# Two-layer decoder with windowed self-attention, cross-attention, recurrent mixer and routed experts

A Trainium2 kernel in Tile, and a series of changes to it. Each change is traced through the code, then its result is given.

The kernel handles 32 batches as 16 pairs, in groups of one or two pairs. Python generators wrapped in `Thread` (`pres`, `main` and the post stages) are stepped alternately by an estimate of tensor-engine time, so their instructions interleave in code order. Each context of 1500 rows is loaded as 125 partitions of 12 chunks into `cxN`, transposed into `cxT` for the first layer's scores, and stored in the DRAM tile `memT`. The second layer reloads it as `amT` for scores and uses `amN` for values, with queries and then results held in three `qo` buffers. Matmuls run on the tensor engine and are evacuated from PSUM by the vector and scalar engines; the semaphores come from Tile's tracking of reads and writes on each tile.

## The inputs

The reference program's inputs, by name, type and shape:

~~~text
x: float32 [32, 56, 128]
ctx_1024: float32 [32, 1500, 128]
L0_attn_wq: float32 [128, 128]
L0_attn_bq: float32 [128]
L0_attn_wk: float32 [128, 128]
L0_attn_bk: float32 [128]
L0_attn_wv: float32 [128, 128]
L0_attn_bv: float32 [128]
L0_attn_wo: float32 [128, 128]
L0_attn_bo: float32 [128]
L0_xattn_Wk: float32 [128, 128]
L0_xattn_Wv: float32 [128, 128]
L0_xattn_bv: float32 [128]
L0_xattn_Wq: float32 [128, 128]
L0_xattn_bq: float32 [128]
L0_xattn_Wo: float32 [128, 128]
L0_xattn_bo: float32 [128]
L0_ffn_w_up: float32 [8, 512, 128]
L0_ffn_w_down: float32 [8, 128, 512]
L0_ffn_b_up: float32 [8, 512]
L0_ffn_b_down: float32 [8, 128]
L0_ffn_w_router: float32 [8, 128]
L1_attn_ln_g: float32 [128]
L1_attn_ln_b: float32 [128]
L1_attn_mix_w: float32 [128, 1, 3]
L1_attn_mix_b: float32 [128]
L1_attn_Wi: float32 [128, 128]
L1_attn_bi: float32 [128]
L1_attn_Wsin: float32 [128, 32]
L1_attn_bsin: float32 [32]
L1_attn_Wd: float32 [128, 32]
L1_attn_bd: float32 [32]
L1_attn_Wsel: float32 [128, 32]
L1_attn_bsel: float32 [32]
L1_attn_Wso: float32 [32, 128]
L1_attn_bso: float32 [128]
L1_attn_Wg: float32 [128, 128]
L1_attn_bg: float32 [128]
L1_attn_Wout: float32 [128, 128]
L1_attn_bout: float32 [128]
L1_xattn_ln_gamma: float32 [128]
L1_xattn_ln_beta: float32 [128]
L1_xattn_w_q: float32 [128, 1024]
L1_xattn_w_kv: float32 [128, 2048]
L1_xattn_w_out: float32 [1024, 128]
L1_xattn_b_out: float32 [128]
L1_xattn_gate: float32 [1]
L1_ffn_shared_gate: float32 [256, 128]
L1_ffn_shared_up: float32 [256, 128]
L1_ffn_shared_down: float32 [128, 256]
L1_ffn_gate_w: float32 [8, 128, 256]
L1_ffn_up_w: float32 [8, 128, 256]
L1_ffn_down_w: float32 [8, 256, 128]
L1_ffn_router_w: float32 [8, 128]
L1_ffn_routing_bias: float32 [8]
~~~

## The kernel

This version passes the check below. Parts that the changes do not touch are left out, as marked.

~~~python
import math
from contextlib import ExitStack
import concourse.bass as bass
import concourse.tile as tile
from concourse import mybir
from concourse.masks import make_identity
from concourse._compat import with_exitstack
F32 = mybir.dt.float32
AF = mybir.ActivationFunctionType
ALU = mybir.AluOpType
AX = mybir.AxisListType
B, S, D, SK = 32, 56, 128, 1500
TP = 2 * S
NPAIR = B // 2
NJ = 2
G = 2 * NJ
T = NJ * TP
GROUPS = [[0], [1]] + [[p, p + 1] for p in range(2, NPAIR, 2)]
NG = len(GROUPS)
H0, DH0, WIN = 16, 8, 32
H1, DH1 = 16, 64
E = 8
U0, U1 = 512, 256
SD = 32
PK, CK = 125, 12
PSPLIT = 112
NS, CS = 3, 4
EPS = 1e-5
NEG = -1.0e30
SQ = [
    "wq0", "wk0", "wv0", "wo0", "xq0", "xk0", "xv0", "xo0", "wi1", "wg1", "wout1",
]
C_SIN = len(SQ) * D
C_DEC = C_SIN + SD
C_SEL = C_DEC + SD
C_R0 = C_SEL + SD
C_R1 = C_R0 + E
N_SQ = C_R1 + E
VEC = [
# ... lines 40 to 42 left out
C_BUP = len(VEC)
N_VEC = C_BUP + E * U0 // D
SVEC = ["bsin1", "bdec1", "bsel1"]
ROW = ["bo0", "xbo0", "bout1", "xbo1"]
C_RB = len(ROW) * D
C_GATE = C_RB + E
N_ROW = C_GATE + 1
CYCLE = 1 / 2400
MATMUL_MIN, TRANSPOSE = 0.23, 0.145
PRE_US, POST_US, PAIR_US = 74.0, 31.0, 80.5
PROJECT_US = 3.6
BLOCKS = ((0, 512), (512, 384))
@with_exitstack
def decoder_kernel(
    ctx: ExitStack,
    tc: tile.TileContext,
# ... lines 59 to 74 left out
):
    nc = tc.nc
    PSUM = bass.MemoryType.PSUM
    P = 128
    NQ = H1 * S
    const = ctx.enter_context(tc.tile_pool(name="const", bufs=1))
    p_s = ctx.enter_context(tc.tile_pool(name="p_s", bufs=3, space=PSUM))
    p_v = ctx.enter_context(tc.tile_pool(name="p_v", bufs=2, space=PSUM))
    p_t = ctx.enter_context(tc.tile_pool(name="p_t", bufs=1, space=PSUM))
    p_f = ctx.enter_context(tc.tile_pool(name="p_f", bufs=2, space=PSUM))
    dram = ctx.enter_context(tc.tile_pool(name="dram", bufs=1, space=bass.MemoryType.DRAM))
    place = {"aside": None}
    def bank(pool, tag):
        if pool is p_f and place["aside"]:
            pool, tag = p_s, "s"
        return pool.tile([P, 512], F32, tag=tag, name=tag)
    class Aside:
        def __init__(self, parts, thread):
            self.parts, self.thread = [[t, 0] for t in parts], thread
            self.slots, self.turn = {}, {}
        def tile(self, shape, tag, bufs):
            n = math.prod(shape[1:])
            if tag not in self.slots:
                self.slots[tag], self.turn[tag] = [], 0
                for _ in range(bufs):
                    part = next(p for p in self.parts if p[1] + n <= p[0].shape[1])
                    assert part is not self.parts[-1] or self.thread.over
                    self.slots[tag].append(part[0][:, part[1] : part[1] + n])
                    part[1] += n
            t = self.slots[tag][self.turn[tag]]
            self.turn[tag] = (self.turn[tag] + 1) % len(self.slots[tag])
            t = t[: shape[0]]
            if len(shape) == 3:
                t = t.rearrange("p (a b) -> p a b", a=shape[1])
            return t
    class Shelf:
        def __init__(self, name, bufs):
            self.pool, self.bufs = ctx.enter_context(tc.tile_pool(name=name, bufs=bufs)), bufs
        def tile(self, shape, dtype, tag, name, bufs=None):
            if place["aside"]:
                return place["aside"].tile(shape, tag, bufs or self.bufs)
            return self.pool.tile(shape, dtype, tag=tag, name=name, bufs=bufs or self.bufs)
    clock = {"pe": 0.0}
    def mm(ps, lhsT, rhs, start=True, stop=True):
        nc.tensor.matmul(ps, lhsT=lhsT, rhs=rhs, start=start, stop=stop)
        n = math.prod(rhs.shape[1:])
        k, m = lhsT.shape[0], math.prod(lhsT.shape[1:])
        part = 0.5 if k <= 32 else 0.25 if m <= 32 else 0.5 if m <= 64 else 1.0
        clock["pe"] += part * max(4 * n * CYCLE + 0.016, MATMUL_MIN)
    def tr(ps, in_):
        k = in_.shape[0]
        nc.tensor.transpose(ps, in_, ident[:k, :k])
        clock["pe"] += TRANSPOSE
    ident = const.tile([P, P], F32, name="ident")
    make_identity(nc, ident)
    sq = const.tile([P, N_SQ], F32, name="sq")
    nc.sync.dma_start(sq[:, : 4 * D], sq_w[:, : 4 * D])
    vec = const.tile([P, N_VEC], F32, name="vec")
    nc.sync.dma_start(vec, vecs)
    row = const.tile([P, N_ROW], F32, name="row")
    nc.sync.dma_start(row, rows.to_broadcast([P, N_ROW]))
    svec = const.tile([SD, len(SVEC)], F32, name="svec")
    nc.sync.dma_start(svec, svecs)
    wso = const.tile([SD, D], F32, name="wso")
    nc.sync.dma_start(wso, wso1)
    bdn = const.tile([E, D], F32, name="bdn")
    nc.sync.dma_start(bdn, bdn0)
    w_sh = const.tile([P, 3 * U1], F32, name="w_sh")
    m1 = const.tile([P, H1, D], F32, name="m1")
    n1 = const.tile([P, H1, D], F32, name="n1")
    cxN = [const.tile([PK, CK, D + 1], F32, name=f"cxN{i}") for i in range(2)]
    amN = [const.tile([PK, CK, D + 1], F32, name=f"amN{i}") for i in range(2)]
    amT = const.tile([P, CK * PK], F32, name="amT")
    for t in (*cxN, *amN):
        nc.gpsimd.memset(t[:, :, D : D + 1], 1.0)
    memT = [dram.tile([P, CK * PK], F32, tag=f"memT{b}", name=f"memT{b}") for b in range(B)]
    qo = [const.tile([P, 2, NQ], F32, name=f"qo{i}") for i in range(3)]
    qpad0 = const.tile([P, G, 64], F32, name="qpad")
    nc.gpsimd.memset(qpad0, 0.0)
    hp0 = const.tile([P, G, S + 2], F32, name="hp")
    nc.gpsimd.memset(hp0, 0.0)
    def load_context(t, b):
        rows_of = mem[b].rearrange("(p c) d -> p c d", p=PK)
        for lo, hi in ((0, PSPLIT), (PSPLIT, PK)):
            nc.sync.dma_start(t[lo:hi, :, :D], rows_of[lo:hi])
    def sqw(name):
        i = SQ.index(name)
        return sq[:, i * D : (i + 1) * D]
    def vcol(name):
        i = VEC.index(name)
        return vec[:, i : i + 1]
    def rowb(name):
        i = ROW.index(name)
        return row[:TP, i * D : (i + 1) * D]
    hmask = const.tile([P, H0], F32, name="hmask")
    nc.gpsimd.memset(hmask, 1.0)
    nc.gpsimd.affine_select(
        out=hmask, in_=hmask, compare_op=ALU.is_ge, fill=0.0, base=0,
        pattern=[[-DH0, H0]], channel_multiplier=1,
    )
    nc.gpsimd.affine_select(
        out=hmask, in_=hmask, compare_op=ALU.is_ge, fill=0.0, base=DH0 - 1,
        pattern=[[DH0, H0]], channel_multiplier=-1,
    )
    hmask4 = const.tile([P, 4], F32, name="hmask4")
    nc.vector.tensor_reduce(hmask4, hmask.rearrange("p (g r) -> p r g", g=4), AX.X, ALU.max)
    vmask = const.tile([P, 4, 32], F32, name="vmask")
    nc.gpsimd.memset(vmask, 1.0)
    for base, sign, op in ((0, 1, ALU.is_ge), (DH0 - 1, -1, ALU.is_ge)):
        nc.gpsimd.affine_select(
            out=vmask, in_=vmask, compare_op=op, fill=0.0, base=base,
            pattern=[[-sign * DH0, 4], [sign, 32]], channel_multiplier=0,
        )
    wmask = const.tile([TP, TP], F32, name="wmask")
    nc.gpsimd.memset(wmask, 0.0)
    for base, step, mult in ((WIN, -1, 1), (WIN, 1, -1)):
        nc.gpsimd.affine_select(
            out=wmask, in_=wmask, compare_op=ALU.is_ge, fill=NEG, base=base,
            pattern=[[step, TP]], channel_multiplier=mult,
        )
    nc.gpsimd.affine_select(
        out=wmask[:, :S], in_=wmask[:, :S], compare_op=ALU.is_ge, fill=NEG,
        base=S - 1, pattern=[[0, S]], channel_multiplier=-1,
    )
    nc.gpsimd.affine_select(
        out=wmask[:, S:], in_=wmask[:, S:], compare_op=ALU.is_ge, fill=NEG,
        base=-S, pattern=[[0, S]], channel_multiplier=1,
    )
    eid = const.tile([TP, NJ, E], F32, name="eid")
    nc.gpsimd.iota(
        eid, pattern=[[0, NJ], [1, E]], base=0, channel_multiplier=0,
        allow_small_or_imprecise_dtypes=True,
    )
    eid_far = const.tile([TP, NJ, E], F32, name="eid_far")
    nc.gpsimd.tensor_scalar(eid_far, eid, float(E), None, ALU.add)
    mhalf = const.tile([P, 1], F32, name="mhalf")
    nc.gpsimd.memset(mhalf, -0.5)
    tgate = const.tile([P, 1], F32, name="tgate")
    nc.scalar.activation(tgate, row[:, C_GATE : C_GATE + 1], AF.Tanh)
    gbias = const.tile([TP, D], F32, name="gbias")
    nc.gpsimd.tensor_scalar(gbias, rowb("xbo1"), tgate[:TP], None, ALU.mult)
    hbg = const.tile([P, 1], F32, name="hbg")
    nc.gpsimd.tensor_scalar(hbg, vcol("bg1"), 0.5, None, ALU.mult)
    hsv = const.tile([SD, len(SVEC)], F32, name="hsv")
    nc.gpsimd.tensor_scalar(hsv, svec, 0.5, None, ALU.mult)
    hwso = const.tile([SD, D], F32, name="hwso")
    nc.gpsimd.tensor_scalar(hwso, wso, 0.5, None, ALU.mult)
    def fold_heads(hw):
        for dst, a, b, sc in ((m1, 0, 1, DH1**-0.5), (n1, 2, 3, 1.0)):
            for q in range(2):
                for par in range(2):
                    ps = bank(p_v, "v")
                    r0 = par * DH1
                    for i in range(4):
                        mm(
                            ps[:, i * D : (i + 1) * D],
                            hw[r0 : r0 + DH1, a, 4 * q + i, :],
                            hw[r0 : r0 + DH1, b, 4 * q + i, :],
                        )
                    nc.vector.tensor_scalar_mul(
                        dst[:, 8 * q + par : 8 * q + 8 : 2, :],
                        ps.rearrange("p (h d) -> p h d", h=4), sc,
                    )
                    yield
    sbig = ctx.enter_context(tc.tile_pool(name="sbig", bufs=1))
    mid = Shelf("mid", 1)
    work = Shelf("work", 2)
    tiny = Shelf("tiny", 4)
    wst = ctx.enter_context(tc.tile_pool(name="wst", bufs=2))
    def here(tile, tag):
        return place["aside"].tile(tile.shape, tag, 1) if place["aside"] else tile
    def contexts_0():
        return amN if place["aside"] else cxN
    def wide_tile(tag, n=T, bufs=1):
        return work.tile([P, T], F32, tag=tag, name=tag, bufs=bufs)[:, :n]
    def tok_tile(tag, bufs=2):
        return work.tile([TP, D], F32, tag=tag, name=tag, bufs=bufs)
    def big_tile(i):
        return mid.tile([P, H0 * TP], F32, tag=f"big{i}", name=f"big{i}")
    def hidden_tile():
        return mid.tile([P, U0 // D, T], F32, tag="hT", name="hT", bufs=2)
    def pair(t, j):
        return t[:, j * TP : (j + 1) * TP]
    def linear(lhsT, rhs, n, m=P):
        ps = bank(p_f, "f")
        mm(ps[:m, :n], lhsT, rhs)
        return ps[:m, :n]
    def affine(out, in_, bias, scale=1.0):
        nc.scalar.activation(out, in_, AF.Identity, bias=bias, scale=scale)
    def transposed(tiles):
        ps = bank(p_f, "f")
        for j, t in enumerate(tiles):
            tr(pair(ps, j), t)
        return ps[:, : len(tiles) * TP]
    def to_features(tiles, tag):
        t = wide_tile(tag)[:, : len(tiles) * TP]
        nc.vector.tensor_copy(t, transposed(tiles))
        return t
    def moments(r):
        st = tiny.tile([TP, 6], F32, tag="st", name="st")
        nc.vector.bn_stats(st, r)
        mv = tiny.tile([TP, 2], F32, tag="mv", name="mv")
        nc.vector.bn_aggr(mv, st)
        return mv
    def scaled(r, mv, mul, add, tag, bufs=2):
        rs = tiny.tile([TP, 1], F32, tag="rs", name="rs")
        nc.gpsimd.tensor_scalar(rs, mv[:, 1:2], mul, add, ALU.mult, ALU.add)
        nc.gpsimd.tensor_tensor(rs, rs, mhalf[:TP], ALU.pow)
        y = tok_tile(tag, bufs)
        nc.vector.tensor_scalar(y, r, mv[:, 0:1], rs, ALU.subtract, ALU.mult)
        return y
    def normalize(r, tag, bufs=2):
        return scaled(r, moments(r), 1.0, EPS, tag, bufs)
    def normalize_twice(r, tag, bufs=2):
        mv = moments(r)
        h = scaled(r, mv, 1.0 + EPS, EPS * EPS, "h")
        return scaled(r, mv, 1.0, EPS, tag, bufs), h
    def plus(a, b, tag="r"):
        r = tok_tile(tag)
        nc.vector.tensor_tensor(r, a, b, ALU.add)
        return r
    def ahead(a, b, tag="res", bufs=2):
        r = tok_tile(tag, bufs)
        nc.gpsimd.tensor_tensor(r, a, b, ALU.add)
        return r
    obias = const.tile([TP, D], F32, name="obias")
    nc.vector.tensor_tensor(
        obias, linear(vcol("bv0").to_broadcast([P, TP]), sqw("wo0"), D, TP), rowb("bo0"), ALU.add
    )
    HOP, NORM, LOAD = 2.5, 6.0, 14.0
    def self_attention(xs):
        nj, nt = len(xs), len(xs) * TP
        xT = to_features(xs, "xT")
        res = [ahead(t, obias) for t in xs]
        yield HOP
        qT, kT, oT = wide_tile("qT0", nt), wide_tile("kT0", nt), wide_tile("oT0", nt)
        affine(qT, linear(sqw("wq0"), xT, nt), vcol("bq0"))
        yield 0
        affine(kT, linear(sqw("wk0"), xT, nt), vcol("bk0"))
        yield 0
        vs, kbs = [], []
        for j in range(nj):
            v = hidden_tile().rearrange("p u t -> p (u t)")[:TP, : H0 * 32]
            v = v.rearrange("p (h f) -> p h f", h=H0)
            nc.vector.tensor_tensor(
                v.rearrange("p (i r) f -> p i r f", i=4),
                linear(pair(xT, j), sqw("wv0"), D, TP)
                .rearrange("p (i f) -> p i f", i=4).unsqueeze(2).to_broadcast([TP, 4, 4, 32]),
                vmask[:TP].unsqueeze(1).to_broadcast([TP, 4, 4, 32]),
                ALU.mult,
            )
            kb = mid.tile([P, 4, TP], F32, tag="kb", name="kb", bufs=2)
            nc.gpsimd.tensor_tensor(
                kb,
                pair(kT, j).unsqueeze(1).to_broadcast([P, 4, TP]),
                hmask4.unsqueeze(2).to_broadcast([P, 4, TP]),
                ALU.mult,
            )
            vs.append(v)
            kbs.append(kb)
            yield HOP
        w = 4 * TP
        for j in range(nj):
            s = big_tile(0)[:TP]
            s3 = s.rearrange("p (h k) -> p h k", h=H0)
            mx = tiny.tile([TP, H0], F32, tag="mx16", name="mx16")
            for i0 in (0, 2):
                pss = []
                for i in (i0, i0 + 1):
                    r = slice(32 * i, 32 * i + 32)
                    ps = bank(p_f, "f")
                    mm(ps[:TP, :w], pair(qT, j)[r], kbs[j][r].rearrange("p h k -> p (h k)"))
                    pss.append(ps)
                for i, ps in zip((i0, i0 + 1), pss):
                    c = slice(4 * i, 4 * i + 4)
                    nc.vector.scalar_tensor_tensor(
                        s3[:, c, :],
                        ps[:TP, :w].rearrange("p (h k) -> p h k", h=4),
                        DH0**-0.5,
                        wmask.unsqueeze(1).to_broadcast([TP, 4, TP]),
                        ALU.mult, ALU.add,
                    )
                    nc.vector.tensor_reduce(mx[:, c], s3[:, c, :], AX.X, ALU.max)
                    nc.vector.tensor_tensor(
                        s3[:, c, :], s3[:, c, :],
                        mx[:, c].unsqueeze(2).to_broadcast([TP, 4, TP]), ALU.subtract,
                    )
                    nc.scalar.activation(
                        s[:, i * w : (i + 1) * w], s[:, i * w : (i + 1) * w], AF.Exp
                    )
                yield 0
            yield 2.5
            st = big_tile(1)[:TP]
            st3 = st.rearrange("p (h q) -> p h q", h=H0)
            for i in range(4):
                ps = bank(p_f, "f")
                for h in range(4):
                    tr(ps[:TP, h * TP : (h + 1) * TP], s3[:, 4 * i + h, :])
                nc.scalar.copy(st[:, i * w : (i + 1) * w], ps[:TP, :w])
                yield 0
            yield HOP
            pz = bank(p_f, "f")
            for r in range(4):
                for i in range(4):
                    mm(
                        pz[32 * i : 32 * i + 32, :TP], vmask[:TP, r, :], st3[:, 4 * i + r, :],
                        start=(r == 0), stop=(r == 3),
                    )
            po = bank(p_f, "f")
            for r in range(4):
                for i in range(4):
                    mm(
                        po[32 * i : 32 * i + 32, :TP], vs[j][:, 4 * i + r, :],
                        st3[:, 4 * i + r, :], start=(r == 0), stop=(r == 3),
                    )
            rz = work.tile([P, TP], F32, tag="o0", name="o0", bufs=1)
            nc.vector.reciprocal(rz, pz[:, :TP])
            nc.vector.tensor_tensor(pair(oT, j), po[:, :TP], rz, ALU.mult)
            yield HOP
        ys = []
        for j in range(nj):
            ys.append(normalize(plus(linear(pair(oT, j), sqw("wo0"), D, TP), res[j]), "y"))
            yield 0
        yield NORM
        return ys
    def load_x0(pp):
        cxN = contexts_0()
        for i in range(2):
            b = 2 * pp + i
            load_context(cxN[i], b)
    def cross_attention_0(xs, g):
        nj, nt, nb = len(xs), len(xs) * TP, 2 * len(xs)
        cxN, qpad = contexts_0(), here(qpad0, "qpad")[:, :nb]
        xT = to_features(xs, "xT")
        res = [ahead(t, rowb("xbo0")) for t in xs]
        yield HOP
        qp, oT, vT = wide_tile("qT0", nt), wide_tile("oT0", nt), wide_tile("kT0", nt)
        affine(qp, linear(sqw("xq0"), xT, nt), vcol("xbq0"))
        yield HOP
        nc.scalar.mul(
            qpad[:, :, :S],
            linear(sqw("xk0"), qp, nt).rearrange("p (b s) -> p b s", b=nb),
            1.0 / math.sqrt(D),
        )
        w = CS * PK
        for p in range(nj):
            cxT = [big_tile(i) for i in range(2)]
            for i in range(2):
                for k in range(NS):
                    ps = bank(p_f, "f")
                    for c in range(CS):
                        tr(ps[:, c * PK : (c + 1) * PK], cxN[i][:, k * CS + c, :D])
                    copy = nc.vector.tensor_copy if k == 1 else nc.scalar.copy
                    copy(cxT[i][:, k * w : (k + 1) * w], ps[:, :w])
                    yield 0
                nc.sync.dma_start(memT[2 * GROUPS[g][p] + i], cxT[i][:, : CK * PK])
            yield 0.4
            pr = cxT[0]
            mx = tiny.tile([P, NS], F32, tag="mx", name="mx")
            for k in range(NS):
                ps = bank(p_f, "f")
                for i in range(2):
                    mm(
                        ps[64 * i : 64 * i + 64, :w], qpad[:, 2 * p + i, :],
                        cxT[i][:, k * w : (k + 1) * w],
                    )
                nc.scalar.copy(pr[:, k * w : (k + 1) * w], ps[:, :w])
                nc.vector.tensor_reduce(
                    mx[:, k : k + 1], pr[:, k * w : (k + 1) * w], AX.X, ALU.max
                )
                yield 0
            nm = tiny.tile([P, 1], F32, tag="nm", name="nm")
            nc.vector.tensor_reduce(nm, mx, AX.X, ALU.max, negate=True)
            for k in range(NS):
                nc.scalar.activation(
                    pr[:, k * w : (k + 1) * w], pr[:, k * w : (k + 1) * w], AF.Exp, bias=nm
                )
            yield 5.0
            pt = cxT[1][:PK, : CK * P].rearrange("p (c q) -> p c q", c=CK)
            for k in range(NS):
                ps = bank(p_f, "f")
                for c in range(CS):
                    lo = (k * CS + c) * PK
                    tr(ps[:PK, c * P : (c + 1) * P], pr[:, lo : lo + PK])
                copy = nc.scalar.copy if k == 1 else nc.vector.tensor_copy
                copy(
                    pt[:, k * CS : (k + 1) * CS, :],
                    ps[:PK].rearrange("p (c q) -> p c q", c=CS),
                )
                yield 0
            yield 0.8
            po = bank(p_f, "f")
            for c in range(CK):
                for i in range(2):
                    mm(
                        po[64 * i : 64 * i + 64, : D + 1], pt[:, c, 64 * i : 64 * i + 64],
                        cxN[i][:, c, :], start=(c == 0), stop=(c == CK - 1),
                    )
            rz = tiny.tile([P, 1], F32, tag="rz", name="rz")
            nc.vector.reciprocal(rz, po[:, D : D + 1])
            o = work.tile([P, D], F32, tag="ao0", name="ao0")
            nc.scalar.activation(o, po[:, :D], AF.Copy, scale=rz)
            if p + 1 < nj:
                load_x0(GROUPS[g][p + 1])
            elif 1 < g < NG - 1:
                load_x0(GROUPS[g + 1][0])
            yield 2.5
            ps = bank(p_f, "f")
            tr(ps[:, :P], o)
            nc.vector.tensor_copy(
                pair(oT, p).rearrange("p (b s) -> p b s", b=2),
                ps[:, :P].rearrange("p (b s) -> p b s", b=2)[:, :, :S],
            )
            yield LOAD if p + 1 < nj else HOP
        affine(vT, linear(sqw("xv0"), oT, nt), vcol("xbv0"))
        yield HOP
        ys = []
        for j in range(nj):
            ys.append(normalize(plus(linear(pair(vT, j), sqw("xo0"), D, TP), res[j]), "y"))
            yield 0
        yield NORM
        return ys
    def top2(lg):
        nj = lg.shape[1]
        def col(tag):
            return tiny.tile([TP, nj], F32, tag=tag, name=tag, bufs=2)
        def all_(tag):
            return tiny.tile([TP, nj, E], F32, tag=tag, name=tag, bufs=2)
        def wide_of(c):
            return c.unsqueeze(2).to_broadcast([TP, nj, E])
# ... lines 505 to 521 left out
    def mix(picks, weights):
        nj = weights[0].shape[1]
        w = tiny.tile([TP, nj, E], F32, tag="wmix", name="wmix", bufs=2)
        t = tiny.tile([TP, nj, E], F32, tag="wtmp", name="wtmp", bufs=2)
        for dst, (_, hot), p in zip((w, t), picks, weights):
            nc.vector.tensor_tensor(dst, hot, p.unsqueeze(2).to_broadcast([TP, nj, E]), ALU.mult)
        nc.vector.tensor_tensor(w, w, t, ALU.add)
        return w
    def router(xT, c0, nj=NJ):
        ps = bank(p_f, "f")
        for j in range(nj):
            mm(ps[:TP, j * E : (j + 1) * E], pair(xT, j), sq[:, c0 : c0 + E])
        return ps[:TP, : nj * E].rearrange("p (j e) -> p j e", j=nj)
    def down(hT, w, nu, j):
        ps = bank(p_f, "f")
        for u in range(nu):
            mm(
                ps[:TP, :D], pair(hT[:, u, :], j), w[:, u * D : (u + 1) * D],
                start=(u == 0), stop=(u == nu - 1),
            )
        return ps[:TP, :D]
    def experts_0(xs):
        nj, nt = len(xs), len(xs) * TP
        nu = U0 // D
        def weights(e):
            wu = wst.tile([P, U0], F32, tag="w0", name="wu0", bufs=4)
            nc.sync.dma_start(wu, wup0[:, e * U0 : (e + 1) * U0])
            wd = wst.tile([P, U0], F32, tag="w0", name="wd0", bufs=4)
            nc.sync.dma_start(wd, wdn0[:, e * U0 : (e + 1) * U0])
            return wu, wd
# ... lines 552 to 554 left out
        lg = tiny.tile([TP, nj, E], F32, tag="lg", name="lg", bufs=2)
        nc.vector.tensor_copy(lg, router(xT, C_R0, nj))
        picks = top2(lg)
        p1 = tiny.tile([TP, nj], F32, tag="p1", name="p1", bufs=2)
        p2 = tiny.tile([TP, nj], F32, tag="p2", name="p2", bufs=2)
# ... lines 560 to 568 left out
        for e in range(E + 1):
# ... lines 570 to 582 left out
            if e == 0:
                wT = work.tile([E, T], F32, tag="wT", name="wT", bufs=1)[:, :nt]
# ... lines 585 to 623 left out
        def state_in(c0, scale, bias, i):
            t = small[:, i * nt : (i + 1) * nt]
            nc.scalar.activation(
                t, linear(sq[:, c0 : c0 + SD], mT, nt, SD), AF.Tanh, bias=bias[:, i : i + 1],
                scale=scale,
            )
            return t
# ... lines 631 to 665 left out
    def query_input(both, g):
        nt = len(both) * TP
        for pp, (t, _) in zip(GROUPS[g], both):
            res1[pp] = ahead(t, gbias, "res1", 4)
        hs = [h for _, h in both]
        xT = wide_tile("xT", nt)
        affine(xT, transposed(hs), vcol("xb1"), vcol("xg1"))
        return xT
# ... lines 674 to 692 left out
    def projected(pp):
        return pp < 0 or pp in done
    def experts_1(xs):
        nu, nj = U1 // D, len(xs)
        n = nj * TP
        def weights(e):
            t = wst.tile([P, 3 * U1], F32, tag="w1", name="w1", bufs=3)
            for i, w in enumerate((gate1, up1, down1)):
                nc.sync.dma_start(t[:, i * U1 : (i + 1) * U1], w[:, e * U1 : (e + 1) * U1])
            return t
        xT = to_features(xs, "pxT")
        yield HOP
        lg = tiny.tile([TP, nj, E], F32, tag="lg", name="lg", bufs=2)
# ... lines 706 to 713 left out
        p1 = tiny.tile([TP, nj], F32, tag="p1", name="p1", bufs=2)
        p2 = tiny.tile([TP, nj], F32, tag="p2", name="p2", bufs=2)
# ... lines 716 to 724 left out
        for e in range(E + 2):
            last = (ws, hT)
            if e <= E:
# ... lines 728 to 731 left out
                hT = mid.tile([P, nu, T], F32, tag="h1", name="h1", bufs=2)[:, :, :n]
# ... lines 733 to 737 left out
                th = mid.tile([P, nu * T], F32, tag="th", name="th")[:, : nu * n]
# ... lines 739 to 764 left out
    def load_x(g):
        xs = []
        for pp in GROUPS[g]:
            t = tok_tile("xin", 4)
            nc.sync.dma_start(t, x[pp * TP : (pp + 1) * TP, :])
            xs.append(t)
        return xs
    xin = {}
    def behind_experts(acc, g):
        xs = yield from recurrent_mixer([normalize_twice(a, "y") for a in acc])
        xT = query_input(xs, g)
        yield HOP
        yield from queries_1(xT, g)
    def pre(g):
        if g == 1:
            yield from behind_experts(early.pop("acc"), 1)
            return
        xs = xin.pop(g)
        if g + 1 < NG:
            xin[g + 1] = load_x(g + 1)
        xs = yield from self_attention(xs)
        xs = yield from cross_attention_0(xs, g)
        acc = yield from experts_0(xs)
        yield NORM
        yield from behind_experts(acc, g)
    early = {}
    def opening(g):
        xs = load_x(g)
        load_x0(GROUPS[g][0])
        yield 0
        xs = yield from self_attention(xs)
        xs = yield from cross_attention_0(xs, g)
        if g == 0:
            load_attended_T(0)
            acc = yield from experts_0(xs)
            early["weights"] = True
            yield from behind_experts(acc, g)
            return
        load_attended(0)
        while "weights" not in early:
            yield None
        acc = yield from experts_0(xs)
        while not leader.over:
            yield None
        place["aside"] = None
        early["acc"] = []
        for a in acc:
            t = tok_tile("acc")
            nc.gpsimd.tensor_copy(t, a)
            early["acc"].append(t)
    attended = set()
    def post(k):
        xs, t0 = [], k * T
        for pp in (2 * k, 2 * k + 1):
            while pp not in attended:
                yield None
            yield HOP
            ps = bank(p_f, "f")
            for h in range(H1):
                mm(
                    ps[:, :TP], n1[:, h, :], qo[pp % 3][:, :, h * S : (h + 1) * S],
                    start=(h == 0), stop=(h == H1 - 1),
                )
            yT = work.tile([P, TP], F32, tag="yT", name="yT")
            nc.vector.tensor_copy(yT, ps[:, :TP])
            done.add(pp)
            yield HOP
            ps = bank(p_f, "f")
            tr(ps[:TP, :D], yT)
            r = tok_tile("pr")
            nc.vector.scalar_tensor_tensor(
                r, ps[:TP, :D], tgate[:TP], res1.pop(pp), ALU.mult, ALU.add
            )
            xs.append(normalize(r, "py", 4))
            if pp % 2 == 0 and k + 1 < NPAIR // 2:
                continue
            yield NORM
            for y in (yield from experts_1(xs)):
                nc.sync.dma_start(out[t0 : t0 + TP, :], y)
                t0 += TP
            xs = []
    def attention():
# ... lines 847 to 850 left out
        for i in range(len(blocks) + 2):
            cur = None
            if i < len(blocks):
                b, q0, n = blocks[i]
                if q0 == 0:
                    if b % 2 == 0 and any(b // 2 == pairs[0] for pairs in GROUPS):
                        yield ("need", b // 2)
                s = sbig.tile([P, CK, n], F32, tag=f"s{n}", name=f"s{n}")[:PK]
                m = mid.tile([P, 2, 512], F32, tag="m", name="m")[:PK, :, :n]
                qT = qo[(b // 2) % 3][:, b % 2, q0 : q0 + n]
                cur = (b, q0, n, s)
                for c in range(CK):
                    ps = bank(p_s, "s")
                    mm(ps[:PK, :n], amT[:, c * PK : (c + 1) * PK], qT)
                    nc.scalar.copy(s[:, c, :], ps[:PK, :n])
                    if c % 2 == 1 and c > 1:
                        a = s[:, 0:2, :] if c == 3 else m
                        nc.vector.tensor_tensor(m, a, s[:, c - 1 : c + 1, :], ALU.max)
                    if c % 2 == 0 and tail:
                        tail.pop(0)()
                    if c == 9 and old is not None:
                        outputs(old)
                        old = None
# ... lines 874 to 876 left out
                if q0 and b + 1 < B:
                    load_attended_T(b + 1)
            elif old is not None:
                outputs(old)
                old = None
# ... lines 882 to 884 left out
            os = []
            nt = prev[2] // P if prev else 0
            for t in range(max(nt, 2)):
                if t < nt:
                    po = values(prev, t)
                    for k in range(3):
                        next(po)
                        if t == 1 and k == 1 and cur:
                            nb = spread(cur, nm)
                            tail = probabilities(cur, nb)
                            for f in tail[:1]:
                                f()
                            tail = tail[1:]
                        yield 0
                    os.append(next(po))
                elif t == 1 and cur:
                    yield 1.0
                    nb = spread(cur, nm)
                    tail = probabilities(cur, nb)
                if t == 0 and cur:
                    if not nt:
# ... lines 906 to 911 left out
            if cur and cur[1] == 0 and cur[0] + 1 < B:
                load_attended(cur[0] + 1)
            prev = cur
    def load_attended(b):
        load_context(amN[b % 2], b)
    def load_attended_T(b):
        nc.sync.dma_start(amT, memT[b])
    def maxima(blk, m):
        nt = blk[2] // P
        ps = bank(p_t, "t")
        for t in range(nt):
            tr(ps[:, t * PK : (t + 1) * PK], m[:, 0, t * P : (t + 1) * P])
        nm = tiny.tile([P, 4], F32, tag="nm1", name="nm1", bufs=2)
        nc.vector.tensor_reduce(
            nm[:, :nt], ps[:, : nt * PK].rearrange("p (t k) -> p t k", t=nt), AX.X, ALU.max,
            negate=True,
        )
        return nm
    def spread(blk, nm):
        n = blk[2]
        ps = bank(p_t, "t")
        for t in range(n // P):
            tr(ps[:PK, t * P : (t + 1) * P], nm[:, t : t + 1].to_broadcast([P, PK]))
        nb = mid.tile([PK, 512], F32, tag="nb", name="nb")[:, :n]
        nc.scalar.copy(nb, ps[:PK, :n])
        return nb
    def probabilities(blk, nb):
        _, _, n, s = blk
        def part(k):
            c = s[:, 3 * k : 3 * k + 3, :]
            nc.vector.tensor_tensor(
                c, c, nb.unsqueeze(1).to_broadcast([PK, 3, n]), ALU.add
            )
            nc.scalar.activation(c, c, AF.Exp)
        return [lambda k=k: part(k) for k in range(4)]
    def values(blk, t):
        b, _, _, s = blk
        po = bank(p_v, "v")
        for c in range(CK):
            mm(
                po[:, : D + 1], s[:, c, t * P : (t + 1) * P], amN[b % 2][:, c, :],
                start=(c == 0), stop=(c == CK - 1),
            )
            if c % 4 == 3:
                yield
        rz = tiny.tile([P, 1], F32, tag="rz1", name="rz1")
        nc.vector.reciprocal(rz, po[:, D : D + 1])
        o = work.tile([P, D], F32, tag="ao", name="ao", bufs=5)
        nc.scalar.activation(o, po[:, :D], AF.Copy, scale=rz)
        yield o
    def outputs(old):
        (b, q0, n, _), os = old
        ps = bank(p_t, "t")
        for t, o in enumerate(os):
            tr(ps[:, t * P : (t + 1) * P], o)
        nc.vector.tensor_copy(qo[(b // 2) % 3][:, b % 2, q0 : q0 + n], ps[:, :n])
        if q0 and b % 2:
            attended.add(b // 2)
    class Thread:
        def __init__(self, gen, aside=None):
            self.gen, self.spent, self.at, self.over = gen, 0.0, 0.0, False
            self.aside = aside
        def step(self):
            t0 = clock["pe"]
            place["aside"] = self.aside
            try:
                lat = next(self.gen)
            except StopIteration:
                lat, self.over = 0, True
            place["aside"] = None
            self.spent += clock["pe"] - t0
            self.at = clock["pe"] + (lat or 0)
            return lat is not None
        def drain(self, *others):
            while not self.over:
                if not self.step():
                    for o in others:
                        if not o.over:
                            o.step()
    flat = sbig.tile([P, CK, 512], F32, tag="s512", name="s512")
    flat = flat.rearrange("p c n -> p (c n)")
    room = sbig.tile([P, CK, 384], F32, tag="s384", name="s384")
    n_hw = 4 * H1 // 2 * D
    hw = flat[:, :n_hw].rearrange("p (a i d) -> p a i d", a=4, i=H1 // 2)
    spare = mid.tile([P, 2, 512], F32, tag="m", name="m")
    folding = Thread(fold_heads(hw))
    aside = Aside([
        spare.rearrange("p c n -> p (c n)"), qo[2].rearrange("p b n -> p (b n)"),
        flat[:, n_hw:], room.rearrange("p c n -> p (c n)"), flat[:, :n_hw],
    ], folding)
    for lo, hi in ((4 * D, 8 * D), (8 * D, N_SQ)):
        nc.sync.dma_start(sq[:, lo:hi], sq_w[:, lo:hi])
    leader, follower = Thread(opening(0)), Thread(opening(1), aside)
    leader.step()
    follower.step()
    nc.sync.dma_start(hw, heads1)
    nc.sync.dma_start(w_sh, shared1)
    place["aside"] = aside
    nc.gpsimd.memset(here(qpad0, "qpad"), 0.0)
    place["aside"] = None
    n = 0
    while not (leader.over and follower.over):
# ... lines 1014 to 1016 left out
        n += 1
    load_x0(GROUPS[2][0])
    xin[2] = load_x(2)
    pres = [Thread(pre(g)) for g in range(NG)]
# ... lines 1021 to 1023 left out
    def until(th, us):
        while not th.over and th.at <= clock["pe"] and th.spent < us:
            if not th.step():
                break
    def finish(th):
        while not th.over:
            if not th.step():
                for i, o in enumerate([o for o in posts if not o.over][:2]):
                    if i == 0 or o.spent < PROJECT_US:
                        o.step()
    while not main.over:
# ... lines 1035 to 1040 left out
        if got and isinstance(got, tuple):
            for g, pairs in enumerate(GROUPS):
                if pairs[0] <= got[1]:
                    finish(pres[g])
            continue
        at = main.spent / PAIR_US
        g = next((g for g in range(1, NG) if not pres[g].over), None)
        if g == 1:
            until(pres[1], 1e9)
        elif g is not None:
            since = 0 if g == 2 else GROUPS[g - 1][0]
            part = (at - since) / (GROUPS[g][0] - since)
# ... lines 1053 to 1067 left out
    def units(w):
        e, u, d = w.shape
        return w.reshape(e, u // D, D, d).transpose(2, 0, 1, 3).reshape(D, -1)
    def heads(w):
        return w.reshape(H1 // 2, 2 * DH1, D).transpose(1, 0, 2)
# ... lines 1073 to 1127 left out
def kernel(**inputs):
# ... lines 1129 to 1132 left out
    for name, a in _packed(inputs).items():
        arrays[f"in_{name}_dram"] = a
        args.append(nc.dram_tensor(f"in_{name}_dram", a.shape, F32, kind="ExternalInput").ap())
    args.append(nc.dram_tensor("out_0_dram", (B * S, D), F32, kind="ExternalOutput").ap())
# ... lines 1137 to 1141 left out
~~~

## The check

Each version is built for the chip and then run in the instruction-level simulator with its race detector on. The run must end, and the outputs must be finite and agree with the reference within bounds. A version can fail by a data race (a PSUM bank conflict among them), a semaphore race, a deadlock, NaN or inf, wrong values, a read of memory that it has not written, or a refusal by the build. The simulator fills memory that was never written with NaN and refuses most reads of bytes that still belong to an earlier tile. Tile gives a tile its slot at its first write; tiles of one tag take their slots in the order in which the code first writes them, while other ready work may be reordered; a deadlock over slots is found when the kernel is built.

## Change 1, to the kernel above

~~~diff
--- before.py
+++ after.py
@@ -49,7 +49,7 @@
 N_ROW = C_GATE + 1
 CYCLE = 1 / 2400
 MATMUL_MIN, TRANSPOSE = 0.23, 0.145
-PRE_US, POST_US, PAIR_US = 74.0, 31.0, 80.5
+PRE_US, POST_US, PAIR_US = 67.0, 31.0, 80.5
 PROJECT_US = 3.6
 BLOCKS = ((0, 512), (512, 384))
 @with_exitstack
@@ -142,12 +142,14 @@
     w_sh = const.tile([P, 3 * U1], F32, name="w_sh")
     m1 = const.tile([P, H1, D], F32, name="m1")
     n1 = const.tile([P, H1, D], F32, name="n1")
-    cxN = [const.tile([PK, CK, D + 1], F32, name=f"cxN{i}") for i in range(2)]
+    cxN = [const.tile([P, CK, D + 1], F32, name=f"cxN{i}") for i in range(2)]
     amN = [const.tile([PK, CK, D + 1], F32, name=f"amN{i}") for i in range(2)]
-    amT = const.tile([P, CK * PK], F32, name="amT")
+    amT = const.tile([P, CK // 2, PK, 2], F32, name="amT")
+    for t in cxN:
+        nc.vector.memset(t[P - 32 :], 0.0)
     for t in (*cxN, *amN):
         nc.gpsimd.memset(t[:, :, D : D + 1], 1.0)
-    memT = [dram.tile([P, CK * PK], F32, tag=f"memT{b}", name=f"memT{b}") for b in range(B)]
+    memT = [dram.tile([32, D // 32, CK * PK], F32, tag=f"memT{b}", name=f"memT{b}") for b in range(B)]
     qo = [const.tile([P, 2, NQ], F32, name=f"qo{i}") for i in range(3)]
     qpad0 = const.tile([P, G, 64], F32, name="qpad")
     nc.gpsimd.memset(qpad0, 0.0)
@@ -301,7 +303,7 @@
     nc.vector.tensor_tensor(
         obias, linear(vcol("bv0").to_broadcast([P, TP]), sqw("wo0"), D, TP), rowb("bo0"), ALU.add
     )
-    HOP, NORM, LOAD = 2.5, 6.0, 14.0
+    HOP, NORM, LOAD, TURN = 2.5, 6.0, 14.0, 10.0
     def self_attention(xs):
         nj, nt = len(xs), len(xs) * TP
         xT = to_features(xs, "xT")
@@ -402,6 +404,42 @@
         for i in range(2):
             b = 2 * pp + i
             load_context(cxN[i], b)
+    def load_turned(t, b):
+        for f in range(D // 32):
+            nc.sync.dma_start(t[32 * f : 32 * f + 32], memT[b][:, f])
+    def turned(t, b, i):
+        big = big_tile(i)
+        u = big[:, : CK * P].rearrange("p (f g i r) -> p r g f i", f=D // 32, g=CK // 2, r=2)
+        for r in range(2):
+            nc.vector.transpose(
+                u[:, r], t[:, r::2, :D].rearrange("p g (f j) -> p g f j", j=32)
+            )
+        u = big[:, : CK * P].rearrange("p (h n) -> p h n", n=64)
+        rows_of = memT[b].rearrange("j f (g n) -> j (f g) n", g=CK // 2)
+        for k in range(P // 32):
+            n = 2 * min(32, PK - 32 * k)
+            nc.sync.dma_start(
+                rows_of[:, :, 64 * k : 64 * k + n], u[32 * k : 32 * k + 32, :, :n]
+            )
+        load_turned(big[:, : PK * CK], b)
+        return big
+    def turned_at_once(t, b, i):
+        big = big_tile(i)
+        u = big[:, : PK * CK]
+        u4 = u.rearrange("p (g k r) -> p g r k", g=CK // 2, r=2)
+        for k in range(NS):
+            ps = bank(p_f, "f")
+            for c in range(CS):
+                tr(ps[:, c * PK : (c + 1) * PK], t[:PK, k * CS + c, :D])
+            copy = nc.vector.tensor_copy if k == 1 else nc.scalar.copy
+            copy(
+                u4[:, 2 * k : 2 * k + 2],
+                ps[:, : CS * PK].rearrange("p (g r k) -> p g r k", g=2, r=2),
+            )
+            yield 0
+        for f in range(D // 32):
+            nc.sync.dma_start(memT[b][:, f], u[32 * f : 32 * f + 32])
+        return big
     def cross_attention_0(xs, g):
         nj, nt, nb = len(xs), len(xs) * TP, 2 * len(xs)
         cxN, qpad = contexts_0(), here(qpad0, "qpad")[:, :nb]
@@ -416,20 +454,17 @@
             linear(sqw("xk0"), qp, nt).rearrange("p (b s) -> p b s", b=nb),
             1.0 / math.sqrt(D),
         )
-        w = CS * PK
         for p in range(nj):
-            cxT = [big_tile(i) for i in range(2)]
+            cxT = []
             for i in range(2):
-                for k in range(NS):
-                    ps = bank(p_f, "f")
-                    for c in range(CS):
-                        tr(ps[:, c * PK : (c + 1) * PK], cxN[i][:, k * CS + c, :D])
-                    copy = nc.vector.tensor_copy if k == 1 else nc.scalar.copy
-                    copy(cxT[i][:, k * w : (k + 1) * w], ps[:, :w])
-                    yield 0
-                nc.sync.dma_start(memT[2 * GROUPS[g][p] + i], cxT[i][:, : CK * PK])
-            yield 0.4
-            pr = cxT[0]
+                b = 2 * GROUPS[g][p] + i
+                if g > 1:
+                    cxT.append(turned(cxN[i], b, i))
+                else:
+                    cxT.append((yield from turned_at_once(cxN[i], b, i)))
+            yield TURN if g > 1 else 0.4
+            pr = cxT[0][:, : PK * CK]
+            w = CS * PK
             mx = tiny.tile([P, NS], F32, tag="mx", name="mx")
             for k in range(NS):
                 ps = bank(p_f, "f")
@@ -454,8 +489,8 @@
             for k in range(NS):
                 ps = bank(p_f, "f")
                 for c in range(CS):
-                    lo = (k * CS + c) * PK
-                    tr(ps[:PK, c * P : (c + 1) * P], pr[:, lo : lo + PK])
+                    lo = (k * CS + c) // 2 * 2 * PK + c % 2
+                    tr(ps[:PK, c * P : (c + 1) * P], pr[:, lo : lo + 2 * PK - 1 : 2])
                 copy = nc.scalar.copy if k == 1 else nc.vector.tensor_copy
                 copy(
                     pt[:, k * CS : (k + 1) * CS, :],
@@ -468,7 +503,7 @@
                 for i in range(2):
                     mm(
                         po[64 * i : 64 * i + 64, : D + 1], pt[:, c, 64 * i : 64 * i + 64],
-                        cxN[i][:, c, :], start=(c == 0), stop=(c == CK - 1),
+                        cxN[i][:PK, c, :], start=(c == 0), stop=(c == CK - 1),
                     )
             rz = tiny.tile([P, 1], F32, tag="rz", name="rz")
             nc.vector.reciprocal(rz, po[:, D : D + 1])
@@ -861,7 +896,7 @@
                 cur = (b, q0, n, s)
                 for c in range(CK):
                     ps = bank(p_s, "s")
-                    mm(ps[:PK, :n], amT[:, c * PK : (c + 1) * PK], qT)
+                    mm(ps[:PK, :n], amT[:, c // 2, :, c % 2], qT)
                     nc.scalar.copy(s[:, c, :], ps[:PK, :n])
                     if c % 2 == 1 and c > 1:
                         a = s[:, 0:2, :] if c == 3 else m
@@ -915,7 +950,7 @@
     def load_attended(b):
         load_context(amN[b % 2], b)
     def load_attended_T(b):
-        nc.sync.dma_start(amT, memT[b])
+        load_turned(amT.rearrange("p g k r -> p (g k r)"), b)
     def maxima(blk, m):
         nt = blk[2] // P
         ps = bank(p_t, "t")
@@ -949,7 +984,7 @@
         po = bank(p_v, "v")
         for c in range(CK):
             mm(
-                po[:, : D + 1], s[:, c, t * P : (t + 1) * P], amN[b % 2][:, c, :],
+                po[:, : D + 1], s[:, c, t * P : (t + 1) * P], amN[b % 2][:PK, c, :],
                 start=(c == 0), stop=(c == CK - 1),
             )
             if c % 4 == 3:
~~~

The context transpose for later groups moves from the tensor engine to 32×32 vector-engine blocks bounced through `memT`, with columns stored as interleaved chunk pairs, and `PRE_US` drops to 67. Two things are to be checked: whether `turned` reads only written rows of `cxN` and leaves every context element at the feature and column its readers expect, and whether `load_turned` refills `big` only after the stores from it.

`turned` passes all 128 partitions of `cxN` to `nc.vector.transpose`. `load_context` writes rows 0 to 124; rows 125 to 127 lie in `t[P - 32 :]`, which `nc.vector.memset` zeroes, so every row read is written. The 32×32 blocks put feature `32f+j` of row `32k+i`, chunk `2g+r`, at partition `32k+j`, column `384f+64g+2i+r`. Stores of 64, 64, 64 and 58 elements fill 250 columns per `g` in `memT[b]`, and `load_turned` returns row `(j, f)` to partition `32f+j`. Row `p` thus sits at column `250g+2p+r`, as in `u4` of `turned_at_once`. The readers `lo : lo + 2 * PK - 1 : 2` and `amT[:, c // 2, :, c % 2]` take exactly those 125 columns.

The four stores read `big` and write `memT[b]`; the four loads after them in the code overwrite `big` and read `memT[b]`. Both are tracked tiles, so each load waits on the stores' completion semaphores, the ordering that the Trainium skill's "DMA: Bandwidth & Descriptors" requires. `PRE_US` falls by 7.0 as 48 transposes of 0.145 leave each two-pair group.

Verdict: it passes the check.

Result: the version passed the check.

## Change 2, on top of change 1

~~~diff
--- before.py
+++ after.py
@@ -149,7 +149,7 @@
         nc.vector.memset(t[P - 32 :], 0.0)
     for t in (*cxN, *amN):
         nc.gpsimd.memset(t[:, :, D : D + 1], 1.0)
-    memT = [dram.tile([32, D // 32, CK * PK], F32, tag=f"memT{b}", name=f"memT{b}") for b in range(B)]
+    memT = [dram.tile([P, CK * PK], F32, tag=f"memT{b}", name=f"memT{b}") for b in range(B)]
     qo = [const.tile([P, 2, NQ], F32, name=f"qo{i}") for i in range(3)]
     qpad0 = const.tile([P, G, 64], F32, name="qpad")
     nc.gpsimd.memset(qpad0, 0.0)
@@ -233,9 +233,16 @@
                             hw[r0 : r0 + DH1, a, 4 * q + i, :],
                             hw[r0 : r0 + DH1, b, 4 * q + i, :],
                         )
+                    res = ps.rearrange("p (h d) -> p h d", h=4)
+                    if dst is m1:
+                        res = ps.rearrange("p (h f j) -> p h j f", h=4, j=32)
                     nc.vector.tensor_scalar_mul(
-                        dst[:, 8 * q + par : 8 * q + 8 : 2, :],
-                        ps.rearrange("p (h d) -> p h d", h=4), sc,
+                        dst[:, 8 * q + par : 8 * q + 8 : 2, :]
+                        if dst is n1 else
+                        dst[:, 8 * q + par : 8 * q + 8 : 2, :].rearrange(
+                            "p h (j f) -> p h j f", j=32
+                        ),
+                        res, sc,
                     )
                     yield
     sbig = ctx.enter_context(tc.tile_pool(name="sbig", bufs=1))
@@ -357,7 +364,7 @@
                         ALU.mult, ALU.add,
                     )
                     nc.vector.tensor_reduce(mx[:, c], s3[:, c, :], AX.X, ALU.max)
-                    nc.vector.tensor_tensor(
+                    nc.gpsimd.tensor_tensor(
                         s3[:, c, :], s3[:, c, :],
                         mx[:, c].unsqueeze(2).to_broadcast([TP, 4, TP]), ALU.subtract,
                     )
@@ -404,9 +411,6 @@
         for i in range(2):
             b = 2 * pp + i
             load_context(cxN[i], b)
-    def load_turned(t, b):
-        for f in range(D // 32):
-            nc.sync.dma_start(t[32 * f : 32 * f + 32], memT[b][:, f])
     def turned(t, b, i):
         big = big_tile(i)
         u = big[:, : CK * P].rearrange("p (f g i r) -> p r g f i", f=D // 32, g=CK // 2, r=2)
@@ -415,13 +419,13 @@
                 u[:, r], t[:, r::2, :D].rearrange("p g (f j) -> p g f j", j=32)
             )
         u = big[:, : CK * P].rearrange("p (h n) -> p h n", n=64)
-        rows_of = memT[b].rearrange("j f (g n) -> j (f g) n", g=CK // 2)
+        rows_of = memT[b].rearrange("(j f) (g n) -> j (f g) n", f=D // 32, g=CK // 2)
         for k in range(P // 32):
             n = 2 * min(32, PK - 32 * k)
             nc.sync.dma_start(
                 rows_of[:, :, 64 * k : 64 * k + n], u[32 * k : 32 * k + 32, :, :n]
             )
-        load_turned(big[:, : PK * CK], b)
+        nc.sync.dma_start(big[:, : PK * CK], memT[b])
         return big
     def turned_at_once(t, b, i):
         big = big_tile(i)
@@ -437,8 +441,9 @@
                 ps[:, : CS * PK].rearrange("p (g r k) -> p g r k", g=2, r=2),
             )
             yield 0
+        rows_of = memT[b].rearrange("(j f) n -> f j n", f=D // 32)
         for f in range(D // 32):
-            nc.sync.dma_start(memT[b][:, f], u[32 * f : 32 * f + 32])
+            nc.sync.dma_start(rows_of[f], u[32 * f : 32 * f + 32])
         return big
     def cross_attention_0(xs, g):
         nj, nt, nb = len(xs), len(xs) * TP, 2 * len(xs)
@@ -451,7 +456,7 @@
         yield HOP
         nc.scalar.mul(
             qpad[:, :, :S],
-            linear(sqw("xk0"), qp, nt).rearrange("p (b s) -> p b s", b=nb),
+            linear(xk0 if g > 1 else sqw("xk0"), qp, nt).rearrange("p (b s) -> p b s", b=nb),
             1.0 / math.sqrt(D),
         )
         for p in range(nj):
@@ -950,7 +955,7 @@
     def load_attended(b):
         load_context(amN[b % 2], b)
     def load_attended_T(b):
-        load_turned(amT.rearrange("p g k r -> p (g k r)"), b)
+        nc.sync.dma_start(amT, memT[b])
     def maxima(blk, m):
         nt = blk[2] // P
         ps = bank(p_t, "t")
@@ -1036,6 +1041,11 @@
     ], folding)
     for lo, hi in ((4 * D, 8 * D), (8 * D, N_SQ)):
         nc.sync.dma_start(sq[:, lo:hi], sq_w[:, lo:hi])
+    xk0 = const.tile([P, D], F32, name="xk0")
+    nc.gpsimd.tensor_copy(
+        xk0.rearrange("p (j f) -> p f j", j=32),
+        sqw("xk0").rearrange("p (f j) -> p f j", j=32),
+    )
     leader, follower = Thread(opening(0)), Thread(opening(1), aside)
     leader.step()
     follower.step()
~~~

This change stores `memT` in a permuted feature order so one transfer reloads it, permutes `m1` and a new `xk0` to match, and moves a softmax subtraction to `nc.gpsimd`. Two things are to be checked: whether every query multiplied with `cxT` or `amT` has the same feature order as that operand, and whether the two sides of `dma_start(amT, memT[b])` agree in shape.

Row `4j+f` of `memT[b]` holds feature `32f+j`, since both writers split the rows as `(j f)`. For `g > 1`, `turned` reloads `big` in that order, and `qpad` comes from `xk0`, whose column `4j+f` is column `32f+j` of `sqw("xk0")`. For groups 0 and 1, `turned_at_once` returns `big` in natural order and `sqw("xk0")` is used. `amT` has `memT` order for every batch, and `m1` stores product column `32f+j` at `4j+f`. `n1` stays natural, like the results formed from `amN`. The orders agree.

`amT` is 128×6×125×2 and `memT[b]` 128×1500. The ranks differ, but 6·125·2 is 1500, both are dense, and a descriptor in the Trainium skill's "DMA: Bandwidth & Descriptors" carries addresses and a byte count, so each row lands whole.

The `xk0` copy reads `sq` columns 640 to 767 after the load of 512 to 1023. `s3` and `mx` are SBUF tiles, within reach of `nc.gpsimd`, and tracked accesses order the subtraction between the reduce and `AF.Exp`.

Verdict: it passes the check.

Result: the version passed the check.

## Change 3, on top of change 2

~~~diff
--- before.py
+++ after.py
@@ -955,7 +955,7 @@
     def load_attended(b):
         load_context(amN[b % 2], b)
     def load_attended_T(b):
-        nc.sync.dma_start(amT, memT[b])
+        nc.sync.dma_start(amT.rearrange("p g k r -> p (g k r)"), memT[b])
     def maxima(blk, m):
         nt = blk[2] // P
         ps = bank(p_t, "t")
~~~

The load in `load_attended_T` now writes `amT` through a view that flattens its three free dimensions into one. Two things are to be checked: whether the flattened view of `amT` matches `memT[b]` in shape and in column order, and whether the feature order in the rows of `memT` agrees with that of the queries built from `m1`.

`amT` is declared `[P, CK // 2, PK, 2]` with dense free dimensions, so `"p g k r -> p (g k r)"` is a 128×1500 view with element `(g, k, r)` at column `250g+2k+r`. `memT[b]` is declared `[P, CK * PK]`, also 128×1500. `turned` fills its 250 columns per `g` with 64, 64, 64 and 58 elements at offset `64k`, each at `2i+r`; `turned_at_once` fills `u4` through the same `(g k r)` split. The score matmul reads `amT[:, c // 2, :, c % 2]`, the 125 columns of chunk `c`. Shape and order agree, and one transfer writes all 192,000 elements.

Both writers of `memT` address its rows as `(j f)` with `f=D // 32`, so row `4j+f` holds feature `32f+j`. In `fold_heads`, `m1` takes `"p (h f j) -> p h j f"` of `ps` into `"p h (j f) -> p h j f"`, so its column `4j+f` is product column `32f+j`. Queries built from `m1` therefore carry feature `32f+j` on partition `4j+f`, where `amT` has it, and the contraction pairs equal features.

Verdict: it passes the check.

Result: the version passed the check.

## Change 4, on top of change 2

~~~diff
--- before.py
+++ after.py
@@ -494,8 +494,8 @@
             for k in range(NS):
                 ps = bank(p_f, "f")
                 for c in range(CS):
-                    lo = (k * CS + c) // 2 * 2 * PK + c % 2
-                    tr(ps[:PK, c * P : (c + 1) * P], pr[:, lo : lo + 2 * PK - 1 : 2])
+                    lo = (k * CS + c) * PK
+                    tr(ps[:PK, c * P : (c + 1) * P], pr[:, lo : lo + PK])
                 copy = nc.scalar.copy if k == 1 else nc.vector.tensor_copy
                 copy(
                     pt[:, k * CS : (k + 1) * CS, :],
@@ -955,7 +955,7 @@
     def load_attended(b):
         load_context(amN[b % 2], b)
     def load_attended_T(b):
-        nc.sync.dma_start(amT, memT[b])
+        nc.sync.dma_start(amT.rearrange("p g k r -> p (g k r)"), memT[b])
     def maxima(blk, m):
         nt = blk[2] // P
         ps = bank(p_t, "t")
~~~

The probability transposes in `cross_attention_0` now take `PK` consecutive columns of `pr` instead of every second column, and `load_attended_T` flattens its view of `amT`. Two things are to be checked: whether the columns of `pr` moved into `pt[:, c]` belong to the context rows in `cxN[i][:PK, c, :]`, and whether the flattened `amT` matches `memT[b]` in shape and order.

`pr` is `cxT[0][:, : PK * CK]`, whose columns follow the `(g k r)` order of `turned` and `turned_at_once`: context row `p` of chunk `2g+r` is at column `250g+2p+r`. The edited transpose takes `lo = (k * CS + c) * PK` and 125 consecutive columns. For chunk 0 those are columns 0 to 124, so `pt[q, 0]` receives the weight of row `q // 2` in chunk `q % 2`. The value matmul multiplies partition `q` of `pt[:, c]` by `cxN[i][:PK, c, :]`. `pt[1, 0]` holds column 1, row 0 of chunk 1, which is context row 1, while `cxN[i][1, 0]` is context row 12. Weights meet the wrong rows in every group.

The flattened `amT` is 128×1500, the shape of `memT[b]`, with element `(g, k, r)` at `250g+2k+r`, so that load is right.

All 1500 columns are still taken once, so the ones column `D` yields the true sum and `rz` stays finite. The first layer's cross-attention is then a finite but wrong mixture, and it flows through the remaining stages into `out`.

Verdict: it gives wrong values.

Result: the version gave wrong values.

~~~text
output 0 (32, 56, 128): relative error 6.301e-01 (under 2e-2 is asked for); farthest at (28, 37, 98): -3.7894744873046875 for 1.2240314483642578
~~~

## Change 5, on top of change 2

~~~diff
--- before.py
+++ after.py
@@ -306,6 +306,11 @@
         r = tok_tile(tag, bufs)
         nc.gpsimd.tensor_tensor(r, a, b, ALU.add)
         return r
+    xk0 = const.tile([P, D], F32, name="xk0")
+    nc.gpsimd.tensor_copy(
+        xk0.rearrange("p (j f) -> p f j", j=32),
+        sqw("xk0").rearrange("p (f j) -> p f j", j=32),
+    )
     obias = const.tile([TP, D], F32, name="obias")
     nc.vector.tensor_tensor(
         obias, linear(vcol("bv0").to_broadcast([P, TP]), sqw("wo0"), D, TP), rowb("bo0"), ALU.add
@@ -955,7 +960,7 @@
     def load_attended(b):
         load_context(amN[b % 2], b)
     def load_attended_T(b):
-        nc.sync.dma_start(amT, memT[b])
+        nc.sync.dma_start(amT.rearrange("p g k r -> p (g k r)"), memT[b])
     def maxima(blk, m):
         nt = blk[2] // P
         ps = bank(p_t, "t")
@@ -1041,11 +1046,6 @@
     ], folding)
     for lo, hi in ((4 * D, 8 * D), (8 * D, N_SQ)):
         nc.sync.dma_start(sq[:, lo:hi], sq_w[:, lo:hi])
-    xk0 = const.tile([P, D], F32, name="xk0")
-    nc.gpsimd.tensor_copy(
-        xk0.rearrange("p (j f) -> p f j", j=32),
-        sqw("xk0").rearrange("p (f j) -> p f j", j=32),
-    )
     leader, follower = Thread(opening(0)), Thread(opening(1), aside)
     leader.step()
     follower.step()
~~~

The creation and filling of `xk0` move up to just before `obias`, and `load_attended_T` writes `amT` through a flattened view. Two things are to be checked: whether the columns of `sq` behind `sqw("xk0")` are already written where the copy is now issued, and whether the flattened `amT` agrees with `memT[b]` in shape and order.

`SQ.index("xk0")` is 5, so `sqw("xk0")` names columns 640 to 767 of `sq`. Before `obias`, the only load of `sq` is `nc.sync.dma_start(sq[:, : 4 * D], sq_w[:, : 4 * D])`, columns 0 to 511. That suffices for `sqw("wo0")` in `obias`, at 384 to 511, but not for the copy into `xk0`. Columns 512 to 1023 are loaded by `for lo, hi in ((4 * D, 8 * D), (8 * D, N_SQ)):`, which stands after the `Aside` object is built, far below. Dependences follow code order: the copy reads first, so the later load is a write after that read and must wait for it. The copy cannot be put behind the load, and it reads bytes of `sq` that nothing has written.

The other place holds. The flattened `amT` is 128×1500 like `memT[b]`, and both keep element `(g, k, r)` at column `250g+2k+r`.

A run on the chip would be wrong too: `xk0` would keep whatever SBUF held, and it forms `qpad` for groups 2 to 8. The simulator stops at the read of `sq`.

Verdict: it reads memory that it has not written, or goes out of bounds.

Result: the version read memory that it had not written, or went out of bounds.

~~~text
RuntimeError: Attempt to read data for sbuf tensor sq_77 (id: 7) accessed memory that's uninitialized
~~~

## Change 6, on top of change 1

~~~diff
--- before.py
+++ after.py
@@ -357,7 +357,7 @@
                         ALU.mult, ALU.add,
                     )
                     nc.vector.tensor_reduce(mx[:, c], s3[:, c, :], AX.X, ALU.max)
-                    nc.vector.tensor_tensor(
+                    nc.gpsimd.tensor_tensor(
                         s3[:, c, :], s3[:, c, :],
                         mx[:, c].unsqueeze(2).to_broadcast([TP, 4, TP]), ALU.subtract,
                     )
@@ -950,7 +950,7 @@
     def load_attended(b):
         load_context(amN[b % 2], b)
     def load_attended_T(b):
-        load_turned(amT.rearrange("p g k r -> p (g k r)"), b)
+        nc.sync.dma_start(amT, memT[b])
     def maxima(blk, m):
         nt = blk[2] // P
         ps = bank(p_t, "t")
@@ -984,7 +984,7 @@
         po = bank(p_v, "v")
         for c in range(CK):
             mm(
-                po[:, : D + 1], s[:, c, t * P : (t + 1) * P], amN[b % 2][:PK, c, :],
+                po[:, : D + 1], s[:, c, t * P : (t + 1) * P], amN[b % 2][:, c, :],
                 start=(c == 0), stop=(c == CK - 1),
             )
             if c % 4 == 3:
~~~

The softmax subtraction moves to `nc.gpsimd`, `load_attended_T` becomes a single transfer from `memT[b]` to `amT`, and the `amN` operand in `values` loses its `:PK` slice. Two things are to be checked: whether `amT` and `memT[b]` as declared agree in shape and row order for that transfer, and whether the unsliced `amN` spans the same partitions as its stationary operand `s`.

`memT[b]` is declared `[32, D // 32, CK * PK]`, and both writers put feature `32f+j` at `[j, f]`, which is flat row `4j+f` of 1500 elements. `amT` is `[P, CK // 2, PK, 2]`, 128 partitions of 1500. Both sides hold 192,000 elements, so the single transfer pours flat row `4j+f` into partition `4j+f`. The version it starts from loads `memT[b][:, f]` into partitions `32f` to `32f+31`, which restores feature `32f+j` to partition `32f+j`. Now partition 1 of `amT` holds feature 32, and only partitions 0 and 127 keep their own feature, because `4j+f = 32f+j` needs `3j = 31f`. `m1` is stored in natural order here, so `mm(ps[:PK, :n], amT[:, c // 2, :, c % 2], qT)` multiplies unlike features, and the scores are wrong for every batch.

`amN` is declared with `PK` partitions, so `amN[b % 2][:, c, :]` spans 125, exactly those of `s`, which is cut by `[:PK]`. The subtraction's operands `s3` and `mx` are SBUF tiles that `nc.gpsimd` reaches.

The softmax still normalises, so the second attention delivers finite but wrong values to `out`.

Verdict: it gives wrong values.

Result: the version gave wrong values.

~~~text
output 0 (32, 56, 128): relative error 4.893e-01 (under 2e-2 is asked for); farthest at (31, 21, 116): -0.7840477228164673 for 2.952829599380493
~~~

## Change 7, on top of change 1

~~~diff
--- before.py
+++ after.py
@@ -357,7 +357,7 @@
                         ALU.mult, ALU.add,
                     )
                     nc.vector.tensor_reduce(mx[:, c], s3[:, c, :], AX.X, ALU.max)
-                    nc.vector.tensor_tensor(
+                    nc.gpsimd.tensor_tensor(
                         s3[:, c, :], s3[:, c, :],
                         mx[:, c].unsqueeze(2).to_broadcast([TP, 4, TP]), ALU.subtract,
                     )
@@ -489,8 +489,8 @@
             for k in range(NS):
                 ps = bank(p_f, "f")
                 for c in range(CS):
-                    lo = (k * CS + c) // 2 * 2 * PK + c % 2
-                    tr(ps[:PK, c * P : (c + 1) * P], pr[:, lo : lo + 2 * PK - 1 : 2])
+                    lo = (k * CS + c) * PK
+                    tr(ps[:PK, c * P : (c + 1) * P], pr[:, lo : lo + PK])
                 copy = nc.scalar.copy if k == 1 else nc.vector.tensor_copy
                 copy(
                     pt[:, k * CS : (k + 1) * CS, :],
~~~

The softmax subtraction in `self_attention` moves to `nc.gpsimd`, and the transposes of `pr` in `cross_attention_0` take `PK` consecutive columns instead of every second one. Two things are to be checked: whether `nc.gpsimd` can reach `s3` and `mx` and is ordered against their other users, and whether the columns put in `pt[:, c]` belong to the context rows in `cxN[i][:PK, c, :]`.

`s` comes from `big_tile(0)` and `mx` from `tiny`, both in SBUF; the PSUM bank `ps` that holds the scores is read only by `nc.vector.scalar_tensor_tensor`. The moved subtraction therefore touches no PSUM. The reduce writes `mx[:, c]`, the subtraction reads it and rewrites `s3[:, c, :]`, and `AF.Exp` reads the same columns; tracked accesses to these tiles make each wait for the one before. This place holds.

Columns of `pr` are laid out by chunk pairs: row `p` of chunk `2g+r` stands at `250g+2p+r`, from `load_turned` for `g > 1` and from `u4` for groups 0 and 1. The edited slice for chunk 1 starts at `lo = 125` and takes columns 125 to 249. Column 125 is row 62 of chunk 1 and column 126 is row 63 of chunk 0, yet they become partitions 0 and 1 of `pt[:, 1]` and are multiplied by rows 0 and 1 of `cxN[i][:PK, 1, :]`. Chunk 0 likewise gets rows 0 to 62 of mixed chunks. Every column is still used once, so the denominator in column `D` is right, but the weighted sum is wrong in every group, and `out` receives finite wrong values.

Verdict: it gives wrong values.

Result: the version gave wrong values.

~~~text
output 0 (32, 56, 128): relative error 6.301e-01 (under 2e-2 is asked for); farthest at (28, 37, 98): -3.789475202560425 for 1.2240314483642578
~~~
